# A change to a kernel

A Trainium2 kernel in raw Bass. Each change is traced through the code before it is run; then its result is given, and at the end why.

## The inputs

The reference program's inputs, by name, type and shape:

~~~text
x: float32 [64, 64, 512]
itok_B_0_6: int32 [64]
L0_cond_W: float32 [512, 512]
L0_cond_A: float32 [8, 16, 512]
L0_cond_Bm: float32 [8, 512, 16]
L0_cond_scalings: float32 [8]
L0_ffn_Wsh_up: float32 [2, 512, 256]
L0_ffn_Wsh_down: float32 [2, 256, 512]
L0_ffn_Wrt_up: float32 [16, 512, 256]
L0_ffn_Wrt_down: float32 [16, 256, 512]
L0_ffn_W_router: float32 [512, 16]
~~~

## The kernel

This version passes the check below. Parts that the changes do not touch are left out, as marked.

~~~python
from contextlib import ExitStack
import concourse.bass as bass
from concourse import mybir
F32 = mybir.dt.float32
BF16 = mybir.dt.bfloat16
F16 = mybir.dt.float16
I32 = mybir.dt.int32
U32 = mybir.dt.uint32
ALU = mybir.AluOpType
ACT = mybir.ActivationFunctionType
AX_X = mybir.AxisListType.X
RMAX = bass.bass_isa.ReduceOp.max
P = 128
B, S, H = 64, 64, 512
TOK = B * S
HK = H // P
D = 256
DM = D // P
E_SH, E_RT = 2, 16
K_TOP = 2
N_AD, RANK = 8, 16
AR = N_AD * RANK
assert AR == P
CHUNK = 256
NT = CHUNK // P
NB = CHUNK // S
NC = TOK // CHUNK
TT = TOK // P
EM = E_SH * DM
EARLY = 6
LATE = NC - EARLY
AHEAD = range(EARLY + 2, EARLY + 6)
NJ = (TOK * K_TOP + E_RT * (P - 1)) // P
# ... lines 34 to 40 stand in the diff
WE = 2 * (WU + WD)
SPLITS = 2 * (E_RT + 1)
A_HALF = NC // 2
SCALED = LIN_W, LIN_A, SH_UP, SH_DN, RT_UP, RT_DN, C_EARLY, C_ALL = range(8)
SH_FIRST, SH_REST, ROUTED = range(3)
# ... lines 46 to 48 left out
HEAD = 2 * (TOP + 1) + H.bit_length() - 1 - (TOP + 1)
assert EARLY == NC - EARLY - 4 and EARLY <= A_HALF and NC % 4 == 0 and NC == E_RT and EM == HK and NG == 8
def adaln_moe_kernel(nc, xT, x_rows, idx, WT, AT, BmT, scal, sh_up, sh_dn, rt_w, w_r, out):
    ctx = ExitStack()
    with ctx:
        def sb(name, shape, dt=F32):
            return ctx.enter_context(nc.sbuf_tensor(name, shape, dt))
        def sem(name):
            return ctx.enter_context(nc.semaphore(name))
        def sems(name, n=2):
            return [sem(f"{name}{s}") for s in range(n)]
        xc_dram = nc.dram_tensor("xc_dram", [TOK, H], F32, kind="Internal").ap()
        xcT_dram = nc.dram_tensor("xcT_dram", [NC, P, HK * CHUNK], F32, kind="Internal").ap()
        s_dram = nc.dram_tensor("s_dram", [TOK, H], F32, kind="Internal").ap()
        r_dram = nc.dram_tensor("r_dram", [NJ * P, H], F32, kind="Internal").ap()
        shw = sb("shw", [P, E_SH, WE], F16)
        rtw = sb("rtw", [P, E_RT + 1, WE], F16)
        def arrived(e):
            return rtw[:, bass.ds(e, 1), :].rearrange("p a n -> p (a n)").bitcast(F32)
        w_place, a_place = 13, 14
        w_in = arrived(w_place).rearrange("p (k h) -> p k h", k=HK)
        at_in = arrived(a_place)[:, 0:HK * AR].rearrange("p (k r) -> p k r", k=HK)
        spare = rtw[:, E_RT, :].bitcast(F32)
        condT_in = spare[:, 0:HK * CHUNK]
        xres = spare[:, HK * CHUNK:].rearrange("p (t h) -> p t h", t=NT)
# ... lines 74 to 80 stand in the diff
        tmp = sb("tmp", [P, EM * CHUNK])
        mid = [tmp[:, s * D:(s + 1) * D] for s in range(2)]
        xp = [v[:].bitcast(F16).rearrange("p (a k t) -> p a k t", a=2, k=HK) for v in (tmp, arena)]
        midT = [tmp[:, (2 + s) * D:(3 + s) * D].bitcast(F16).rearrange("p (a m t) -> p a m t", a=2, m=DM) for s in range(2)]
        region = sb("region", [P, HK * H + HK * AR + H + HK * E_RT])
        def carve(sizes):
            at, views = 0, []
            for shape, dt in sizes:
                n = 1
                for d in shape:
                    n *= d
                words = n * (4 if dt is F32 else 2) // 4
                v = region[:, at:at + words]
                at += words
                if dt is not F32:
                    v = v.bitcast(dt)
                if len(shape) == 2:
                    v = v.rearrange("p (a b) -> p a b", a=shape[0])
                if len(shape) == 3:
                    v = v.rearrange("p (a b c) -> p a b c", a=shape[0], b=shape[1])
                views.append(v)
            assert at <= HK * H + HK * AR + H + HK * E_RT
            return views
        wt, at_, bmt, wr = carve([((2, HK, H), F16), ((2, HK, AR), F16), ((H,), F32), ((HK, E_RT), F32)])
        acc0, acc1, pref = carve([((TT, E_RT), F32)] * 3)
# ... lines 106 to 113 stand in the diff
            return late[:, bass.ds(c * NT * H, n * NT * H)].rearrange("p (t h) -> p t h", h=H)
        def routed_row(slot, r, t):
            at = ((NC + slot * K_TOP + r) * NT + t) * H
            return late[:, at:at + H]
        ident = sb("ident", [P, P])
        lower = sb("lower", [P, P], BF16)
        ones = sb("ones", [P, P], BF16)
        iota_p = xam[1][:].bitcast(F16).rearrange("p (l n) -> p l n", n=GRP // 2)
        iota_e = sb("iota_e", [P, E_RT])
        tok_no = sb("tok_no", [P, TT], F16)
        part_i = sb("part_i", [P, 1], I32)
        part_f = sb("part_f", [P, 1])
        ad_i = sb("ad_i", [P, 1], I32)
# ... lines 127 to 129 left out
        idx_b = sb("idx_b", [P, B], I32)
# ... lines 131 to 134 left out
        best_i_c = [sb(f"best_i_c{s}", [P, NT, 8], U32) for s in range(2)]
# ... lines 136 to 143 left out
        hi_i, lo_i = [arena[:, at + n * K_TOP * TT:at + (n + 1) * K_TOP * TT].bitcast(I32)
                      .rearrange("p (r t) -> p r t", r=K_TOP) for n in range(2)]
        at += 2 * K_TOP * TT
        hi_f, lo_f = [arena[:, at + n * K_TOP * TT // 2:at + (n + 1) * K_TOP * TT // 2].bitcast(F16)
                      .rearrange("p (r t) -> p r t", r=K_TOP) for n in range(2)]
        cnt_i = sb("cnt_i", [P, E_RT], I32)
        tiles_i = sb("tiles_i", [P, E_RT], I32)
# ... lines 151 to 154 left out
        pos = sb("pos", [P, K_TOP, TT], I32)
        past = sb("past", [P, E_RT])
        tile_col = sb("tile_col", [P, 1])
        tile_e = sb("tile_e", [1, NJ_ALL // 2, 4], I32)
        tok = sb("tok", [P, NJ_ALL], I32)
# ... lines 160 to 163 left out
        expo = sb("expo", [P, len(SCALED)], I32)
        neg_expo = sb("neg_expo", [P, len(SCALED)], I32)
        scale = sb("scale", [P, len(SCALED)], I32)
        unscale = sb("unscale", [P, len(SCALED)], I32)
# ... lines 168 to 170 left out
        x_expo = [sb(f"x_expo{s}", [P, 1], I32) for s in range(2)]
        x_unscale = [sb(f"x_unscale{s}", [P, 1], I32) for s in range(2)]
        x_scale = [sb(f"x_scale{s}", [P, 1], I32) for s in range(2)]
        un_cond = [sb(f"un_cond{s}", [P, 1]) for s in range(2)]
# ... lines 175 to 186 stand in the diff
            sem("lot_max_ready"), sem("lot_sum_ready"), sem("largest_ready"), sem("reduced"), sem("scale_ready"), sem("un_ready"))
        w_half, w_split, c_chunk_ready = sem("w_half"), sem("w_split"), sem("c_chunk_ready")
# ... lines 189 to 195 stand in the diff
        lin_half, lin_split = sem("lin_half"), sem("lin_split")
        x_max_found, x_max_ready, x_reduced = sem("x_max_found"), sem("x_max_ready"), sem("x_reduced")
        x_expo_ready, x_scale_ready = sem("x_expo_ready"), sem("x_scale_ready")
        x_half, x_split = sem("x_half"), sem("x_split")
        act_loaded, act_used = sems("act_loaded"), sem("act_used")
        xa_ready, xam_ready = sem("xa_ready"), sem("xam_ready")
        cond_ready, rows_ready = sem("cond_ready"), sem("rows_ready")
        xpose_ready, condT_ready = sem("xpose_ready"), sem("condT_ready")
        rows_stored, condT_stored = sems("rows_stored"), sems("condT_stored")
        logit_ready, logit_copied, best_ready = sem("logit_ready"), sem("logit_copied"), sem("best_ready")
        place_found, top_ready = sem("place_found"), sem("top_ready")
        onehot_ready, prefix_ready = sem("onehot_ready"), sem("prefix_ready")
        shifted_ready, exp_ready = sem("shifted_ready"), sem("exp_ready")
        tile_col_ready, tile_row_ready = sem("tile_col_ready"), sem("tile_row_ready")
        place_ready, place_used, sorted_ready = sem("place_ready"), sem("place_used"), sem("sorted_ready")
        up_ready, gelu_ready = sem("up_ready"), sem("gelu_ready")
# ... lines 212 to 219 stand in the diff
        rrow_stored = sems("rrow_stored")
        y_loaded, e_loaded, c_r_loaded = sems("y_loaded"), sems("e_loaded"), sems("c_r_loaded", 4)
        half_weighed, weighed, e_half_weighed, e_weighed = (
            sem("half_weighed"), sem("weighed"), sem("e_half_weighed"), sem("e_weighed"))
        out_stored, e_stored = sem("out_stored"), sem("e_stored")
        block = ctx.enter_context(nc.Block())
        def flat(ap):
            return ap.rearrange("p k t -> p (k t)")
        def chunk_rows(dram, c):
            return dram[bass.ds(c * CHUNK, CHUNK), :].rearrange("(t p) h -> p t h", p=P)
        def chunk_T(dram, c):
# ... lines 231 to 236 stand in the diff
            return region[:, HK * H:HK * H + HK * CHUNK] if c % 2 == 0 and c < EARLY else condT_in
        def late_condT(s, c=None):
            if c in AHEAD:
                return (arena[:], xres.rearrange("p t h -> p (t h)"),
                        *[v[:].rearrange("p t h -> p (t h)") for v in rows])[c - AHEAD[0]]
            at = (NC + 4 * K_TOP + s) * NT * H
            return late[:, at:at + HK * CHUNK]
        def late_tmp(s):
            at = (NC + 4 * K_TOP + 2) * NT * H
            return late[:, at:at + EM * CHUNK] if s else tmp[:]
# ... lines 247 to 253 left out
        def _(sp):
# ... lines 255 to 273 left out
            def store_cond(c, s):
                sp.wait_ge(rows_ready, NT * c + NT)
                sp.dma_start(chunk_rows(xc_dram, c), rows[s][:]).then_inc(rows_stored[s], 16)
                sp.wait_ge(condT_ready, NT * c + NT)
                sp.dma_start(chunk_T(xcT_dram, c), flat(hid[s][:])).then_inc(condT_stored[s], 16)
# ... lines 279 to 296 left out
            with sp.Fori(E_RT // 4 - 1, A_HALF - 2) as i:
# ... lines 298 to 319 left out
            def store_early_sums(c):
                sp.wait_ge(shared_ready, NT * c + NT)
                sp.dma_start(chunk_rows(s_dram, c), rows[c % 2][:]).then_inc(rows_stored[c % 2], 16)
                if c + 1 < EARLY:
                    load_x(c + 1)
            sp.wait_ge(cond_ready, TT)
            for c in range(2, 5):
                next_condT(c)
            store_early_sums(0)
            next_condT(5)
# ... lines 330 to 337 stand in the diff
            for c in AHEAD:
                if c >= AHEAD[2]:
                    sp.wait_ge(rows_stored[c % 2], 16 * (A_HALF + EARLY // 2))
                sp.dma_start(late_condT(c % 2, c), chunk_T(xcT_dram, c)).then_inc(ahead_loaded, 16)
# ... lines 342 to 351 stand in the diff
                sp.wait_ge(actT_ready, 2 * i + s + 1)
                if 2 * i + s + 2 not in AHEAD:
                    load_condT(2 * i + s + 2, s, late_condT(s))
                sp.wait_ge(y_loaded[s], 16 * (i - EARLY // 2 + 1))
# ... lines 356 to 362 left out
            sp.wait_ge(r_dn_ready, NJ)
# ... lines 364 to 376 left out
            def store_early(k, n):
                sp.wait_ge(e_weighed, k + n)
                sp.dma_start(out[k * CHUNK:(k + n) * CHUNK, :].rearrange("(t p) h -> p t h", p=P),
# ... lines 380 to 397 left out
        def _(pool):
# ... lines 399 to 403 left out
            nc.gpsimd.memset(ident[:], 0.0).then_inc(masks, 1)
# ... lines 405 to 407 left out
            nc.gpsimd.affine_select(out=ident[:], in_=ident[:], compare_op=ALU.not_equal, fill=1.0, base=0,
# ... lines 409 to 420 left out
            for c in range(2, NC):
                x_reduce(c, c % 2)
                if c == NC // 2 + 1:
                    reduce_max(3, RT_UP, C_ALL)
            reduce_max(4, C_ALL, C_ALL + 1)
            pool.wait_ge(onehot_ready, 1)
            nc.gpsimd.iota(iota_j, [[1, NJ_ALL], [0, GRP]], base=0, channel_multiplier=0,
                           allow_small_or_imprecise_dtypes=True).then_inc(sort_iotas, 1)
            nc.gpsimd.iota(iota_p, [[1, P], [0, GRP // 2]], base=0, channel_multiplier=0,
                           allow_small_or_imprecise_dtypes=True).then_inc(sort_iotas, 1)
# ... lines 431 to 454 stand in the diff
                for r in range(K_TOP):
                    for t in range(NT):
                        n = c * NT + t
                        nc.gpsimd.indirect_dma_start(
                            out=routed_row(slot, r, t), out_offset=None, in_=r_dram,
                            in_offset=bass.IndirectOffsetOnAxis(ap=pos[:, r, n:n + 1].bitcast(U32), axis=0),
                        ).then_inc(c_r_loaded[slot], 16)
            pool.wait_ge(r_dn_ready, NJ)
            for s in range(2):
                pool.wait_ge(rrow_stored[s], 16 * (NJ_2 + 1 - s))
# ... lines 465 to 476 left out
        def _(act):
            def high(dst, src, n):
                nc.scalar.activation(dst, src, ACT.Copy, scale=col(scale, n).bitcast(F32)).then_inc(w_half, 1)
            def high_shared(u):
                part, place, n = shared_w(u)
                nc.scalar.activation(part(0), place, ACT.Copy, scale=col(scale, n).bitcast(F32)).then_inc(w_half, 1)
            def high_routed(e):
                act.wait_ge(w_split, 2 * e + 1)
                high(rtw[:, bass.ds(e, 1), UP_HI:UP_HI + WU].rearrange("p a n -> p (a n)"), arrived(e + 1)[:, 0:WU], RT_UP)
                act.wait_ge(w_split, 2 * e + 2)
                high(rtw[:, bass.ds(e, 1), DN_HI:DN_HI + WD].rearrange("p a n -> p (a n)"), arrived(e + 1)[:, WU:], RT_DN)
            def high_condT(c, s, n=C_ALL, early=False, place=None):
# ... lines 489 to 496 left out
                src, by = place or (early_condT(c) if early else late_condT(s, c)), col(scale, n).bitcast(F32)
                nc.scalar.activation(actT[s][:, 0], by_block(src), ACT.Copy, scale=by).then_inc(condT_half, 1)
            def lot_sums(e):
# ... lines 500 to 504 left out
                for u in range(2):
                    place = rtw[:, 0, u * WU:(u + 1) * WU] if e > 5 else shw[:, u, DN_LO:DN_LO + WD]
                    last = nc.scalar.activation(place, arrived(e + 1)[:, u * WU:(u + 1) * WU], ACT.Abs,
                                                accum_out=lot_max[:, u, e:e + 1])
                last.then_inc(lot_sum_ready, 1)
            def high_linear(dst, src, n):
                nc.scalar.activation(dst, src, ACT.Copy, scale=col(scale, n).bitcast(F32)).then_inc(lin_half, 1)
            def high_x(c, s):
                act.wait_ge(x_scale_ready, c - 1)
                act.wait_ge(act_used, c - 1)
                nc.scalar.activation(xp[s][:, 0], act_in[s][:], ACT.Copy, scale=x_scale[s][:].bitcast(F32)).then_inc(x_half, 1)
# ... lines 516 to 583 left out
            with act.Fori(A_HALF // 2 + 1, A_HALF - 1) as i:
# ... lines 585 to 588 left out
            def gelus(c, s, n=SH_REST, early=False, blocks=range(EM)):
# ... lines 590 to 594 left out
                for em in blocks:
                    act.wait_ge(up_ready, EM * c + em + 1)
                    nc.scalar.activation(place[:, em * CHUNK:(em + 1) * CHUNK], UP[em % 2][:, 0:CHUNK], ACT.Gelu,
                                         scale=col(un_up, n)).then_inc(gelu_ready, 1)
            def high_hid(c, s, n=SH_REST, early=False):
# ... lines 600 to 602 left out
                else:
                    act.wait_ge(down_ready, NT * c - NT)
                act.wait_ge(gelu_ready, EM * c + EM)
                nc.scalar.activation(hidT[s][:, 0], by_block(place), ACT.Copy, scale=col(to_mid, n)).then_inc(hid_half, 1)
# ... lines 607 to 623 left out
                high_hid(c, c % 2, SH_FIRST, early=True)
                if c + 2 < EARLY:
                    high_condT(c + 2, c % 2, C_EARLY, early=True)
            act.wait_ge(un_ready, 3)
# ... lines 628 to 657 stand in the diff
            r_rows(NJ - 1, NJ_2, 0)
            def late_step(c, s):
                gelus(c + 1, 1 - s)
# ... lines 661 to 666 stand in the diff
            for c in range(EARLY + 2, NC - 2):
                late_step(c, c % 2)
            gelus(NC - 1, 1)
            high_hid(NC - 1, 1)
        @block.vector
        def _(dve):
# ... lines 673 to 682 left out
            link(nc.vector.tensor_scalar(mask[:], idx_b[:], ad_f[:], sc_col[:], ALU.is_equal, ALU.mult))
            def mask_xa(c, s):
                dve.wait_ge(xa_ready, c + 1)
                nc.vector.tensor_tensor(
                    xam[s][:].rearrange("p (b t) -> p b t", b=NB), XA[:, 0:CHUNK].rearrange("p (b t) -> p b t", b=NB),
                    mask[:, bass.ds(c * NB, NB)].unsqueeze(2).to_broadcast([P, NB, S]), ALU.mult,
                ).then_inc(xam_ready, 1)
            def top(c, s):
# ... lines 691 to 693 left out
                nc.vector.tensor_copy(lg[:, bass.ds(c * NT, NT), :], lg_c[s][:])
# ... lines 695 to 697 left out
                nc.vector.tensor_copy(best[:, bass.ds(c * NT, NT), :], best_c[s][:, :, 0:K_TOP])
# ... lines 699 to 701 left out
                nc.vector.tensor_copy(chosen[:, :, bass.ds(c * NT, NT)],
                                      best_i_c[s][:, :, 0:K_TOP].rearrange("p t r -> p r t")).then_inc(top_ready, 1)
            def row_max(c, s):
                dve.wait_ge(rows_ready, NT * c + NT)
                nc.vector.tensor_reduce(c_chunk[:, bass.ds(c, 1)], rows[s][:].rearrange("p t h -> p (t h)"), AX_X, ALU.max,
                                        apply_absolute_value=True).then_inc(c_chunk_ready, 1)
            def lot_maxima(at):
                e = 4 * at[0] + at[1]
                dve.wait_ge(w_loaded[e], 16)
                nc.vector.tensor_reduce(lot_max[:, :, bass.ds(e, 1)].rearrange("p u a -> p (u a)"),
# ... lines 712 to 720 left out
            def result_scales(n, c, up, dn):
# ... lines 722 to 724 left out
                nc.vector.scalar_tensor_tensor(col(un_dn, n), col(un_up, n), float(1 << HEAD), col(unscale, dn).bitcast(F32),
                                               ALU.mult, ALU.mult).then_inc(un_ready, 1)
            def low(dst, src, n, hi, half):
                dve.wait_ge(w_half, half)
                nc.vector.scalar_tensor_tensor(dst, src, col(scale, n).bitcast(F32), hi, ALU.mult, ALU.subtract).then_inc(w_split, 1)
# ... lines 730 to 740 left out
            def x_scales(c, s):
# ... lines 742 to 746 left out
                nc.vector.tensor_scalar(x_scale[s][:], x_expo[s][:], -1.0, float((TOP + 2 * BIAS) * EXP_ONE),
                                        ALU.mult, ALU.add).then_inc(x_scale_ready, 1)
            def x_low(c, s):
                dve.wait_ge(x_half, c - 1)
                nc.vector.tensor_tensor(un_cond[s][:], x_unscale[s][:].bitcast(F32), col(unscale, LIN_W).bitcast(F32), ALU.mult)
                nc.vector.scalar_tensor_tensor(xp[s][:, 1], act_in[s][:], x_scale[s][:].bitcast(F32), xp[s][:, 0],
                                               ALU.mult, ALU.subtract).then_inc(x_split, 1)
# ... lines 754 to 773 left out
            def low_linear(dst, src, n, hi, half):
                dve.wait_ge(lin_half, half)
                nc.vector.scalar_tensor_tensor(dst, src, col(scale, n).bitcast(F32), hi, ALU.mult, ALU.subtract).then_inc(lin_split, 1)
# ... lines 777 to 808 left out
            nc.vector.tensor_reduce(col(largest, C_EARLY), c_chunk[:, 0:EARLY], AX_X, ALU.max).then_inc(largest_ready, 1)
            scales(3, RT_UP, C_ALL)
            result_scales(SH_FIRST, C_EARLY, SH_UP, SH_DN)
            def low_condT(c, s, place=None, n=C_ALL):
                dve.wait_ge(condT_half, c + 1)
                nc.vector.scalar_tensor_tensor(actT[s][:, 1], by_block(place or late_condT(s, c)), col(scale, n).bitcast(F32),
                                               actT[s][:, 0], ALU.mult, ALU.subtract).then_inc(actT_ready, 1)
            def low_early(c):
                low_condT(c, c % 2, early_condT(c), C_EARLY if c < EARLY else C_ALL)
            def low_early_hid(c):
                dve.wait_ge(hid_half, c + 1)
                nc.vector.scalar_tensor_tensor(hidT[c % 2][:, 1], by_block(tmp[:]), col(to_mid, SH_FIRST),
                                               hidT[c % 2][:, 0], ALU.mult, ALU.subtract).then_inc(hid_ready, 1)
            def add_x(c, tiles=range(NT)):
# ... lines 823 to 825 left out
                for t in tiles:
                    dve.wait_ge(down_ready, NT * c + t + 1)
                    nc.vector.scalar_tensor_tensor(rows[s][:, t, :], DOWN[t][:], col(un_dn, SH_FIRST), xres[:, t, :],
                                                   ALU.mult, ALU.add).then_inc(shared_ready, 1)
# ... lines 830 to 849 left out
            nc.vector.tensor_reduce(col(largest, C_ALL), c_chunk[:], AX_X, ALU.max).then_inc(largest_ready, 1)
# ... lines 851 to 861 left out
            while d < TT:
                nc.vector.tensor_copy(dst[:, 0:d, :], src[:, 0:d, :])
                link(nc.vector.tensor_tensor(dst[:, d:, :], src[:, d:, :], src[:, :TT - d, :], ALU.add))
                if d == 2:
                    link(nc.vector.tensor_tensor(lg[:], lg[:], best[:, :, 0:1].to_broadcast([P, TT, E_RT]), ALU.subtract))
                    nc.vector.tensor_tensor(best[:, :, 1:2], best[:, :, 1:2], best[:, :, 0:1], ALU.subtract).then_inc(shifted_ready, 1)
# ... lines 868 to 900 left out
            def places(g):
# ... lines 902 to 913 left out
                nc.vector.tensor_tensor(in_val[s], in_val[s], tok_no[:, at].unsqueeze(1).to_broadcast([P, NJ_ALL, GRP]),
                                        ALU.mult).then_inc(place_ready, 1)
# ... lines 916 to 929 left out
            scales(4, C_ALL, C_ALL + 1)
            result_scales(SH_REST, C_ALL, SH_UP, SH_DN)
            result_scales(ROUTED, C_ALL, RT_UP, RT_DN)
# ... lines 933 to 935 left out
            nc.vector.tensor_scalar(tok[:], INV[:, 0:NJ_ALL], float(TOK // 2), None, ALU.add).then_inc(sorted_ready, 1)
            add_x(3, range(1))
            low_early(5)
            low_early_hid(4)
# ... lines 940 to 949 stand in the diff
                nc.vector.tensor_scalar(midT[s][:, 0], src, col(to_mid, ROUTED), None, ALU.mult).then_inc(midT_half, 1)
# ... lines 951 to 969 stand in the diff
            link(nc.vector.reciprocal(gate[:, 0, :], zsum[:]))
            link(nc.vector.tensor_tensor(gate[:, 1, :], gate[:, 0, :], best[:, :, 1], ALU.mult))
            def low_hid(c, s):
                dve.wait_ge(hid_half, c + 1)
                nc.vector.scalar_tensor_tensor(hidT[s][:, 1], by_block(late_tmp(s)), col(to_mid, SH_REST),
                                               hidT[s][:, 0], ALU.mult, ALU.subtract).then_inc(hid_ready, 1)
            def add_routed(c, r, slot, signal):
                for t in range(NT):
                    y = sum_rows(c)[:, t, :]
                    last = nc.vector.scalar_tensor_tensor(y, routed_row(slot, r, t), gate[:, r, bass.ds(c * NT + t, 1)], y,
                                                          ALU.mult, ALU.add)
                last.then_inc(signal, 1)
            def weigh(c, slot, m, n, half, done):
# ... lines 983 to 985 left out
                add_routed(c, 1, slot, done)
            def weigh_late(i, s, last=False):
                m = i - EARLY // 2 + 1
                dve.wait_ge(y_loaded[s], 16 * m)
                slot, nth = (2 + s, EARLY // 2 + 1) if last else (s, m)
                weigh(2 * i + s, slot, nth, 2 * i + s - EARLY + 1, half_weighed, weighed)
            def add_shared(c, first=False):
# ... lines 993 to 996 left out
                for t in range(NT):
                    dve.wait_ge(down_ready, NT * c + t + 1)
                    y = sum_rows(c)[:, t, :]
                    nc.vector.scalar_tensor_tensor(y, DOWN[t][:], col(un_dn, SH_REST), y, ALU.mult, ALU.add).then_inc(shared_ready, 1)
# ... lines 1001 to 1025 left out
        def _(pe):
            mm = nc.tensor.matmul
            PASSES = ((0, 0), (0, 1), (1, 0))
            def adapter_inputs(c, i, s, first=False, whole=False):
# ... lines 1030 to 1035 left out
                for k in range(HK):
                    for n, (ap, bp) in enumerate(PASSES[0:1] if whole else PASSES):
                        last = mm(XA[:, 0:CHUNK], at_in[:, k, :] if whole else at_[:, ap, k, :],
                                  act_in[s][:, k, :] if whole else xp[s][:, bp, k, :],
                                  start=(k == 0 and n == 0), stop=(k == HK - 1 and (whole or n == 2)))
                last.then_inc(xa_ready, 1)
            def cond_products(c, s, t, whole=False):
# ... lines 1043 to 1045 left out
                for k in range(HK):
                    for n, (ap, bp) in enumerate(PASSES[0:1] if whole else PASSES):
                        last = mm(COND[NT * s + t][:], act_in[s][:, k, at] if whole else xp[s][:, ap, k, at],
                                  w_in[:, k, :] if whole else wt[:, bp, k, :], start=(k == 0 and n == 0), stop=False)
                if t == NT - 1:
                    last.then_inc(act_used, 1)
            def adapter_products(c, s):
                pe.wait_ge(xam_ready, c + 1)
                for t in range(NT):
                    mm(COND[NT * s + t][:], xam[s][:, t * P:(t + 1) * P], bmt, start=False, stop=True).then_inc(cond_ready, 1)
            def cond_transposes(c, s, first=False):
                for t in range(NT):
# ... lines 1058 to 1060 left out
                    for k in range(HK):
                        last = nc.tensor.transpose(XPOSE[t][:, k * P:(k + 1) * P], rows[s][:, t, k * P:(k + 1) * P], ident[:])
                    last.then_inc(xpose_ready, 1)
            def router_products(c, s, first=False):
# ... lines 1065 to 1067 left out
                for t in range(NT):
                    for k in range(HK):
                        last = mm(LOGIT[:, t * E_RT:(t + 1) * E_RT], hid[s][:, k, t * P:(t + 1) * P], wr[:, k, :],
                                  start=(k == 0), stop=(k == HK - 1))
                last.then_inc(logit_ready, 1)
# ... lines 1073 to 1091 left out
            def prefix_products():
                pe.wait_ge(onehot_ready, 1)
                mm(PRE[:], lower[:], oh_sum[:].rearrange("p t e -> p (t e)"), start=True, stop=True)
                mm(TOT[:], ones[:], oh_sum[:].rearrange("p t e -> p (t e)"), start=True, stop=True).then_inc(prefix_ready, 1)
            def tile_expert_product():
                pe.wait_ge(tile_col_ready, 1)
                mm(TILE_E[0:1, 0:NJ_ALL + 2], tile_col[:], ident[:, 0:NJ_ALL + 2], start=True, stop=True).then_inc(tile_row_ready, 1)
            def inversion_products(g):
                pe.wait_ge(place_ready, g + 1)
                for n in range(GRP):
                    last = mm(INV[:, 0:NJ_ALL], in_part[g % 2][:, :, n], in_val[g % 2][:, :, n],
                              start=(g == 0 and n == 0), stop=(g == NG - 1 and n == GRP - 1))
                last.then_inc(place_used, 1)
            def shared_up(i, s, first=False, blocks=range(EM)):
                c = 2 * i + s
                pe.wait_ge(actT_ready, c + 1)
                for em in blocks:
# ... lines 1109 to 1111 left out
                    for k in range(HK):
                        for n, (wp, xp) in enumerate(PASSES):
                            w0 = (UP_HI, UP_LO)[wp] + k * D + m * P
                            last = mm(UP[em % 2][:, 0:CHUNK], shw[:, e, w0:w0 + P], actT[s][:, xp, k, :],
                                      start=(k == 0 and n == 0), stop=(k == HK - 1 and n == 2))
                    last.then_inc(up_ready, 1)
            def shared_down(i, s, first=False, tiles=range(NT)):
                c = 2 * i + s
                pe.wait_ge(hid_ready, c + 1)
                for t in tiles:
                    if not first:
                        pe.wait_ge(shared_ready, NT * c - NT + t + 1)
                    for em in range(EM):
                        for n, (xp, wp) in enumerate(PASSES):
                            w0 = (DN_HI, DN_LO)[wp] + em % DM * H
                            last = mm(DOWN[t][:], hidT[s][:, xp, em, t * P:(t + 1) * P], shw[:, em // DM, w0:w0 + H],
                                      start=(em == 0 and n == 0), stop=(em == EM - 1 and n == 2))
                    last.then_inc(down_ready, 1)
# ... lines 1130 to 1139 left out
            shared_down(0, 0, first=True, tiles=range(1))
            shared_up(0, 1, blocks=range(3, EM))
            shared_down(0, 0, first=True, tiles=range(1, NT))
            for t in range(NT):
                shared_up(1, 0, blocks=range(2 * t, 2 * t + 2))
                shared_down(0, 1, tiles=range(t, t + 1))
# ... lines 1146 to 1150 left out
            for t in range(NT):
                shared_down(1, 0, tiles=range(t, t + 1))
                inversion_products(2 + t)
            for t in range(NT):
                shared_up(2, 0, blocks=range(2 * t, 2 * t + 2))
                inversion_products(4 + 2 * t)
                inversion_products(5 + 2 * t)
# ... lines 1158 to 1182 stand in the diff
                pe.wait_ge(r_gelu_ready, j + 1)
                if not first:
                    pe.wait_ge(midT_ready, j - 1)
                for m in range(DM):
                    last = nc.tensor.transpose(R_MT[s][:, m * P:(m + 1) * P], mid[s][:, m * P:(m + 1) * P], ident[:])
                last.then_inc(midT_psum, 1)
            def r_down(j, s, e, first=False):
                pe.wait_ge(midT_ready, j + 1)
                if not first:
                    pe.wait_ge(rrow_ready, j - 1)
                for m in range(DM):
                    for n, (xp, wp) in enumerate(PASSES):
                        w0 = (DN_HI, DN_LO)[wp] + m * H
                        last = mm(R_DN[s][:], midT[s][:, xp, m, :], rtw[:, bass.ds(e, 1), w0:w0 + H].rearrange("p a h -> p (a h)"),
                                  start=(m == 0 and n == 0), stop=(m == DM - 1 and n == 2))
                last.then_inc(r_dn_ready, 1)
# ... lines 1199 to 1238 stand in the diff
            r_down(NJ - 1, 0, e[2])
            shared_up(EARLY // 2, 0, blocks=range(1, EM))
            pe.wait_ge(rrow_ready, NJ)
            with pe.Fori(EARLY // 2, A_HALF - 1) as i:
                shared_up(i, 1)
                shared_down(i, 0)
                shared_up(i + 1, 0)
                shared_down(i, 1)
            shared_up(A_HALF - 1, 1)
            shared_down(A_HALF - 1, 0)
            shared_down(A_HALF - 1, 1)
def kernel(x, itok_B_0_6, L0_cond_W, L0_cond_A, L0_cond_Bm, L0_cond_scalings, L0_ffn_Wsh_up, L0_ffn_Wsh_down,
# ... lines 1251 to 1257 left out
    a = np.asarray(L0_cond_A).reshape(AR, H)
    arrays = {
        "xT": np.ascontiguousarray(x.reshape(NC, CHUNK, HK, P).transpose(0, 3, 2, 1)).reshape(NC, P, HK * CHUNK),
        "x_rows": np.ascontiguousarray(x.reshape(TOK, H)),
        "idx": np.asarray(itok_B_0_6),
        "WT": blocks(np.asarray(L0_cond_W).T, 1, HK, H)[:, 0],
        "AT": blocks(a.T, 1, HK, AR)[:, 0],
        "BmT": np.ascontiguousarray(np.asarray(L0_cond_Bm).transpose(0, 2, 1)).reshape(AR, H),
        "scal": np.repeat(np.asarray(L0_cond_scalings), RANK).reshape(AR, 1),
        "sh_up": blocks(L0_ffn_Wsh_up, E_SH, HK, D).reshape(P, E_SH * WU),
        "sh_dn": blocks(L0_ffn_Wsh_down, E_SH, DM, H).reshape(P, E_SH * WD),
        "rt_w": np.concatenate([blocks(L0_ffn_Wrt_up, E_RT, HK, D).reshape(P, E_RT, WU),
                                blocks(L0_ffn_Wrt_down, E_RT, DM, H).reshape(P, E_RT, WD)], axis=2),
# ... lines 1271 to 1276 left out
    out = nc.dram_tensor("out", [TOK, H], F32, kind="ExternalOutput").ap()
    adaln_moe_kernel(nc, *args, out)
    r = run_bass_kernel_spmd(nc, [arrays], core_ids=[0])
    return r.results[0]["out"].reshape(B, S, H)
~~~

## The check

Each version is built for the chip and then run in the instruction-level simulator with its race detector on. The run must end, and the outputs must be finite and agree with the reference within bounds. A version can fail by a data race, a semaphore race, a deadlock, NaN or inf, wrong values, a read of memory that it has not written, or a refusal by the build. The simulator fills memory that was never written with NaN and refuses most reads of bytes that still belong to an earlier tile.

## Change 1, to the kernel above

~~~diff
--- before.py
+++ after.py
@@ -34,7 +34,12 @@
 NJ_2 = NJ // 2
 NJ_ALL = NJ + 1
 assert NJ % 2 == 1
+assert NJ % 6 == 1
 GRP = 8
+RING = 3
+TURN = 2 * RING
+FIRST = RING + 1
+TURNS = NJ // TURN
 NG = TT // GRP * K_TOP
 WU, WD = HK * D, DM * H
 UP_HI, UP_LO, DN_HI, DN_LO = 0, WU, 2 * WU, 2 * WU + WD
@@ -74,7 +79,8 @@
         act_in = [sb(f"act_in{s}", [P, HK, CHUNK]) for s in range(2)]
         rows = [sb(f"rows{s}", [P, NT, H]) for s in range(2)]
         hid = [sb(f"hid{s}", [P, HK, CHUNK]) for s in range(2)]
-        xam = [sb(f"xam{s}", [P, CHUNK]) for s in range(2)]
+        xam_both = sb("xam", [P, 2 * CHUNK])
+        xam = [xam_both[:, s * CHUNK:(s + 1) * CHUNK] for s in range(2)]
         actT = [v[:].rearrange("p k t -> p (k t)").bitcast(F16).rearrange("p (a k t) -> p a k t", a=2, k=HK) for v in act_in]
         hidT = [v[:].rearrange("p k t -> p (k t)").bitcast(F16).rearrange("p (a k t) -> p a k t", a=2, k=EM) for v in hid]
         arena = sb("arena", [P, HK * CHUNK])
@@ -106,8 +112,12 @@
         inv_bufs = carve([((P, GRP), F16), ((NJ_ALL, GRP), F16)] * 2 + [((NJ_ALL, GRP), F16)])
         in_part, in_val, iota_j = inv_bufs[0:4:2], inv_bufs[1:4:2], inv_bufs[4]
         assert (2 * GRP * P + 3 * GRP * NJ_ALL) // 2 <= HK * H
-        routed_bufs = carve([((H,), F32), ((2, HK, P), F16), ((H,), F32)] * 2)
-        xg, xgT, rrow = routed_bufs[0::3], routed_bufs[1::3], routed_bufs[2::3]
+        routed_bufs = carve([((H,), F32)] * RING + [((2, H), F16)] * 2 + [((H,), F32)])
+        xg = routed_bufs[0:RING]
+        xh = routed_bufs[RING:RING + 2] + [xam_both[:].bitcast(F16).rearrange("p (a h) -> p a h", a=2)]
+        halves = [v[:].rearrange("p k t -> p (k t)")[:, n * H:(n + 1) * H] for v in hid for n in range(2)]
+        xgT = [v.bitcast(F16).rearrange("p (a k t) -> p a k t", a=2, k=HK) for v in halves[0:RING]]
+        rrow = [routed_bufs[RING + 2], halves[RING]]
         late = rtw[:].rearrange("p e n -> p (e n)").bitcast(F32)
         assert (NC + 4 * K_TOP) * NT * H + (2 * HK + EM) * CHUNK <= E_RT * WE // 2
         def sum_rows(c, n=1):
@@ -175,12 +185,12 @@
         w_to_a = sb("w_to_a", [P, 1])
         def col(v, n):
             return v[:, n:n + 1]
-        slot_idx = [sb(f"slot_idx{s}", [P, 1], I32) for s in range(2)]
+        slot_idx = [sb(f"slot_idx{s}", [P, 1], I32) for s in range(RING)]
         bank = [ctx.enter_context(nc.psum_tensor(f"bank{i}", [P, 512], F32)) for i in range(8)]
         XA, COND, XPOSE, LOGIT = bank[0], bank[1:3] + bank[6:8], bank[3:5], bank[5]
         PRE, TOT, INV, TILE_E = bank[6], bank[7], bank[0], bank[5]
         UP, DOWN = bank[1:3], bank[3:5]
-        R_XT, R_UP, R_MT, R_DN = [bank[0], bank[5]], bank[6:8], bank[2:0:-1], bank[3:5]
+        R_UP, R_MT, R_DN = bank[6:8], bank[2:0:-1], bank[3:5]
         w_adapters, w_mask, w_cond, w_shared = sem("w_adapters"), sem("w_mask"), sem("w_cond"), sem("w_shared")
         w_loaded = sems("w_loaded", E_RT)
         lot_max_ready, lot_sum_ready, largest_ready, reduced, scale_ready, un_ready = (
@@ -189,7 +199,7 @@
         ahead_loaded = sem("ahead_loaded")
         condT_loaded, condT_half, actT_ready = sems("condT_loaded"), sem("condT_half"), sem("actT_ready")
         hid_half, hid_ready = sem("hid_half"), sem("hid_ready")
-        xgT_half, midT_half = sem("xgT_half"), sem("midT_half")
+        xh_half, midT_half = sem("xh_half"), sem("midT_half")
         iotas, masks, consts = sem("iotas"), sem("masks"), sem("consts")
         sort_iotas, val_found = sem("sort_iotas"), sem("val_found")
         v_step = sem("v_step")
@@ -212,8 +222,8 @@
         down_ready, shared_ready = sem("down_ready"), sem("shared_ready")
         x_loaded = sem("x_loaded")
         idx_first, idx_ready = sem("idx_first"), sem("idx_ready")
-        xg_loaded = sems("xg_loaded")
-        xgT_psum, xgT_ready = sem("xgT_psum"), sem("xgT_ready")
+        xg_loaded = sems("xg_loaded", RING)
+        xh_first, xh_ready, xgT_loaded = sem("xh_first"), sem("xh_ready"), sems("xgT_loaded", RING)
         r_up_ready, r_gelu_ready = sem("r_up_ready"), sem("r_gelu_ready")
         midT_psum, midT_ready = sem("midT_psum"), sem("midT_ready")
         r_dn_ready, rrow_ready = sem("r_dn_ready"), sem("rrow_ready")
@@ -231,6 +241,8 @@
             return dram[bass.ds(c, 1)].rearrange("a p n -> p (a n)")
         def tile_rows(dram, n):
             return dram[bass.ds(n * P, P), :]
+        def turn(i, m):
+            return TURN * i + m, m % RING, 2 * i + m // RING
         def early_condT(c):
             if c == 0:
                 return tmp[:]
@@ -330,8 +342,23 @@
             for c in range(1, 3):
                 store_early_sums(c)
             next_condT(EARLY)
-            for c in range(3, EARLY):
-                store_early_sums(c)
+            def transpose_x(i, m, done=None):
+                j, r, n = turn(i, m)
+                if isinstance(i, int) and j < RING:
+                    sp.wait_ge(down_ready, NT * EARLY - NT if m < 2 else NT * EARLY)
+                sp.wait_ge(sorted_ready, 1)
+                if isinstance(i, int) and j < FIRST:
+                    sp.wait_ge(xh_first, j + 1)
+                else:
+                    sp.wait_ge(xh_ready, done)
+                sp.dma_start_transpose(xgT[r].rearrange("p a k t -> p (a k) t"),
+                                       xh[r].rearrange("p a h -> p (a h)")).then_inc(xgT_loaded[r], 16)
+            store_early_sums(3)
+            transpose_x(0, 0)
+            transpose_x(0, 1)
+            store_early_sums(4)
+            transpose_x(0, 2)
+            store_early_sums(5)
             next_condT(EARLY + 1)
             sp.wait_ge(sorted_ready, 1)
             sp.wait_ge(shared_ready, NT * EARLY)
@@ -342,10 +369,20 @@
             def store_r(j, s):
                 sp.wait_ge(rrow_ready, j + 1)
                 sp.dma_start(tile_rows(r_dram, j), rrow[s]).then_inc(rrow_stored[s], 16)
-            with sp.Fori(0, NJ_2) as i:
-                for s in range(2):
-                    store_r(2 * i + s, s)
-            store_r(NJ - 1, 0)
+            def move_step(i, m):
+                j = TURN * i + m
+                if not (isinstance(i, int) and j == 0):
+                    store_r(j - 1, (m - 1) % 2)
+                transpose_x(i + (m + RING) // TURN, (m + RING) % TURN, j)
+            for m in range(TURN):
+                move_step(0, m)
+            with sp.Fori(1, TURNS - 1) as i:
+                for m in range(TURN):
+                    move_step(i, m)
+            for m in range(NJ - RING - TURN * (TURNS - 1)):
+                move_step(TURNS - 1, m)
+            for j in range(NJ - RING - 1, NJ):
+                store_r(j, j % 2)
             def load_y(c, s):
                 sp.dma_start(sum_rows(c), chunk_rows(x_rows, c)).then_inc(y_loaded[s], 16)
             def late_loads(i, s):
@@ -431,24 +468,26 @@
             pool.wait_ge(sorted_ready, 1)
             for s in range(2):
                 pool.wait_ge(rows_stored[s], 16 * A_HALF)
-            def gather(i, s, first):
-                j = 2 * i + s
+            def gather(i, m):
+                j, r, n = turn(i, m)
+                first = isinstance(i, int) and j < 2 * RING + 1
                 copied = idx_first if first else idx_ready
                 if not first:
-                    pool.wait_ge(xgT_psum, j - 1)
-                nc.gpsimd.tensor_copy(slot_idx[s][:], tok[:, bass.ds(j, 1)]).then_inc(copied, 1)
+                    pool.wait_ge(xh_ready, j - RING - FIRST + 1)
+                elif j >= RING:
+                    pool.wait_ge(xh_first, j - RING + 1)
+                nc.gpsimd.tensor_copy(slot_idx[r][:], tok[:, bass.ds(j, 1)]).then_inc(copied, 1)
                 pool.wait_ge(sorted_ready, 1)
-                pool.wait_ge(copied, j + 1 if first else j - 1)
+                pool.wait_ge(copied, j + 1 if first else j - 2 * RING)
                 nc.gpsimd.indirect_dma_start(
-                    out=xg[s], out_offset=None, in_=xc_dram,
-                    in_offset=bass.IndirectOffsetOnAxis(ap=slot_idx[s][:].bitcast(U32), axis=0),
-                ).then_inc(xg_loaded[s], 16)
-            for s in range(2):
-                gather(0, s, True)
-            with pool.Fori(1, NJ_2) as i:
-                for s in range(2):
-                    gather(i, s, False)
-            gather(NJ_2, 0, False)
+                    out=xg[r], out_offset=None, in_=xc_dram,
+                    in_offset=bass.IndirectOffsetOnAxis(ap=slot_idx[r][:].bitcast(U32), axis=0),
+                ).then_inc(xg_loaded[r], 16)
+            for m in range(TURN + 1):
+                gather(0, m)
+            with pool.Fori(1, TURNS) as i:
+                for m in range(TURN):
+                    gather(i, m + 1)
             def gather_back(c, slot, used=None, before=0):
                 if used is not None:
                     pool.wait_ge(used, before)
@@ -628,30 +667,37 @@
             def r_gelu(j, s):
                 act.wait_ge(r_up_ready, j + 1)
                 nc.scalar.activation(mid[s], R_UP[s][:, 0:D], ACT.Gelu, scale=col(un_up, ROUTED)).then_inc(r_gelu_ready, 1)
-            def r_high(j, s):
-                act.wait_ge(xgT_psum, j + 1)
-                nc.scalar.activation(xgT[s][:, 0], R_XT[s][:].rearrange("p (k t) -> p k t", k=HK), ACT.Copy,
-                                     scale=col(scale, C_ALL).bitcast(F32)).then_inc(xgT_half, 1)
+            def r_high(i, m):
+                j, r, n = turn(i, m)
+                act.wait_ge(xg_loaded[r], 16 * (n + 1))
+                if not (isinstance(i, int) and j < RING):
+                    act.wait_ge(xgT_loaded[r], 16 * n)
+                nc.scalar.activation(xh[r][:, 0], xg[r], ACT.Copy, scale=col(scale, C_ALL).bitcast(F32)).then_inc(xh_half, 1)
             def r_rows(j, i, s, first=False):
                 if not first:
                     act.wait_ge(rrow_stored[s], 16 * i)
                 act.wait_ge(r_dn_ready, j + 1)
                 nc.scalar.activation(rrow[s], R_DN[s][:], ACT.Copy, scale=col(un_dn, ROUTED)).then_inc(rrow_ready, 1)
-            def r_step(j, i, s, first=False):
-                r_gelu(j, s)
-                r_high(j + 2, s)
-                if not (first and j == 0):
-                    r_rows(j - 1, i - 1 + s, 1 - s, first and j < 3)
+            def r_step(i, m):
+                j = TURN * i + m
+                r_gelu(j, m % 2)
+                r_high(i + (m + RING) // TURN, (m + RING) % TURN)
+                if not (isinstance(i, int) and j == 0):
+                    r_rows(j - 1, RING * i + (m - 1) // 2, (m - 1) % 2, isinstance(i, int) and j < 3)
             r_high(0, 0)
             high_condT(EARLY, 0, early=True)
-            r_high(1, 1)
-            for j in range(4):
-                r_step(j, j // 2, j % 2, first=True)
-            with act.Fori(2, NJ_2 - 1) as i:
-                for s in range(2):
-                    r_step(2 * i + s, i, s)
-            r_step(NJ - 3, NJ_2 - 1, 0)
+            r_high(0, 1)
+            r_high(0, 2)
+            for m in range(TURN):
+                r_step(0, m)
+            with act.Fori(1, TURNS - 1) as i:
+                for m in range(TURN):
+                    r_step(i, m)
+            for m in range(NJ - RING - TURN * (TURNS - 1)):
+                r_step(TURNS - 1, m)
             high_condT(EARLY + 1, 1, place=early_condT(EARLY + 1))
+            r_gelu(NJ - RING, (NJ - RING) % 2)
+            r_rows(NJ - RING - 1, (NJ - RING - 1) // 2, (NJ - RING - 1) % 2)
             for j in range(NJ - 2, NJ):
                 r_gelu(j, j % 2)
                 r_rows(j - 1, (j - 1) // 2, (j - 1) % 2)
@@ -661,6 +707,7 @@
                 high_condT(c + 2, s)
                 high_hid(c + 1, 1 - s)
             gelus(EARLY, 0)
+            act.wait_ge(rrow_stored[1], 16 * NJ_2)
             high_hid(EARLY, 0)
             for s in range(2):
                 late_step(EARLY + s, s)
@@ -940,10 +987,12 @@
             add_x(3, range(1, NT))
             low_early_hid(5)
             add_x(4, range(1))
-            def low_xgT(j, s):
-                dve.wait_ge(xgT_half, j + 1)
-                nc.vector.scalar_tensor_tensor(xgT[s][:, 1], R_XT[s][:].rearrange("p (k t) -> p k t", k=HK),
-                                               col(scale, C_ALL).bitcast(F32), xgT[s][:, 0], ALU.mult, ALU.subtract).then_inc(xgT_ready, 1)
+            def low_x(i, m):
+                j, r, n = turn(i, m)
+                first = isinstance(i, int) and j < FIRST
+                dve.wait_ge(xh_half, j + 1)
+                nc.vector.scalar_tensor_tensor(xh[r][:, 1], xg[r], col(scale, C_ALL).bitcast(F32), xh[r][:, 0],
+                                               ALU.mult, ALU.subtract).then_inc(xh_first if first else xh_ready, 1)
             def split_midT(j, s):
                 dve.wait_ge(midT_psum, j + 1)
                 src = R_MT[s][:, 0:D].rearrange("p (m t) -> p m t", m=DM)
@@ -951,19 +1000,22 @@
                 dve.wait_ge(midT_half, j + 1)
                 nc.vector.scalar_tensor_tensor(midT[s][:, 1], src, col(to_mid, ROUTED), midT[s][:, 0],
                                                ALU.mult, ALU.subtract).then_inc(midT_ready, 1)
-            low_xgT(0, 0)
+            low_x(0, 0)
             add_x(4, range(1, NT))
-            low_xgT(1, 1)
+            low_x(0, 1)
+            low_x(0, 2)
             add_x(5)
             low_early(EARLY)
-            with dve.Fori(0, NJ_2 - 1) as i:
-                for s in range(2):
-                    low_xgT(2 * i + s + 2, s)
-                    split_midT(2 * i + s, s)
-            low_xgT(NJ - 1, 0)
-            split_midT(NJ - 3, 0)
+            def split_step(i, m):
+                low_x(i + (m + RING) // TURN, (m + RING) % TURN)
+                split_midT(TURN * i + m, m % 2)
+            with dve.Fori(0, TURNS - 1) as i:
+                for m in range(TURN):
+                    split_step(i, m)
+            for m in range(NJ - RING - TURN * (TURNS - 1)):
+                split_step(TURNS - 1, m)
             low_condT(EARLY + 1, 1, early_condT(EARLY + 1))
-            for j in range(NJ - 2, NJ):
+            for j in range(NJ - RING, NJ):
                 split_midT(j, j % 2)
             dve.wait_ge(exp_ready, 1)
             link(nc.vector.tensor_reduce(zsum[:], lg[:], AX_X, ALU.add))
@@ -1158,25 +1210,20 @@
             shared_down(1, 1)
             shared_up(2, 1)
             shared_down(2, 0)
-            def r_transpose_x(j, i, s, first=False):
-                pe.wait_ge(xg_loaded[s], 16 * (i + 1))
-                if not first:
-                    pe.wait_ge(xgT_ready, j - 1)
-                for k in range(HK):
-                    last = nc.tensor.transpose(R_XT[s][:, k * P:(k + 1) * P], xg[s][:, k * P:(k + 1) * P], ident[:])
-                last.then_inc(xgT_psum, 1)
             def r_experts(i):
                 return nc.values_load_multi_w_load_instructions(
                     tile_e[0:1, bass.ds(i, 1), 0:4].rearrange("p a m -> p (a m)"), engines=(mybir.EngineType.PE,), min_val=0, max_val=E_RT - 1,
                     skip_runtime_bounds_check_because="a count of experts, cut off at the last one by the vector engine")[1]
-            def r_up(j, s, e, first=False):
-                pe.wait_ge(xgT_ready, j + 1)
+            def r_up(i, m, e, first=False):
+                j, r, n = turn(i, m)
+                s = m % 2
+                pe.wait_ge(xgT_loaded[r], 16 * (n + 1))
                 if not first:
                     pe.wait_ge(r_gelu_ready, j - 1)
                 for k in range(HK):
                     for n, (xp, wp) in enumerate(PASSES):
                         w0 = (UP_HI, UP_LO)[wp] + k * D
-                        last = mm(R_UP[s][:, 0:D], xgT[s][:, xp, k, :], rtw[:, bass.ds(e, 1), w0:w0 + D].rearrange("p a d -> p (a d)"),
+                        last = mm(R_UP[s][:, 0:D], xgT[r][:, xp, k, :], rtw[:, bass.ds(e, 1), w0:w0 + D].rearrange("p a d -> p (a d)"),
                                   start=(k == 0 and n == 0), stop=(k == HK - 1 and n == 2))
                 last.then_inc(r_up_ready, 1)
             def r_transpose_mid(j, s, first=False):
@@ -1199,40 +1246,31 @@
             pe.wait_ge(w_split, SPLITS)
             pe.wait_ge(sorted_ready, 1)
             pe.wait_ge(gelu_ready, EM * EARLY)
-            def r_round(i, first=False):
-                e = r_experts(i)
-                for s in range(2):
-                    j = 2 * i + s
-                    r_down(j, s, e[s], first)
-                    r_transpose_mid(j + 1, 1 - s, first and s == 0)
-                    r_up(j + 2, s, e[2 + s])
-                    r_transpose_x(j + 4, i + 2, s)
-            for s in range(2):
-                r_transpose_x(s, 0, s, first=True)
-                shared_down(2, 1, tiles=range(s, s + 1))
+            def r_round(i, m, e, first=False):
+                j, s = TURN * i + m, m % 2
+                r_down(j, s, e[s], first)
+                r_transpose_mid(j + 1, 1 - s, first and m == 0)
+                r_up(i + (m + 2) // TURN, (m + 2) % TURN, e[2 + s])
+            def r_turn(i, first=False):
+                for m in range(0, TURN, 2):
+                    e = r_experts(RING * i + m // 2)
+                    r_round(i, m, e, first and m == 0)
+                    r_round(i, m + 1, e, first and m == 0)
+            shared_down(2, 1)
             e = r_experts(0)
             r_up(0, 0, e[0], first=True)
-            r_transpose_x(2, 1, 0)
             r_transpose_mid(0, 0, first=True)
-            r_up(1, 1, e[1], first=True)
-            r_transpose_x(3, 1, 1)
+            r_up(0, 1, e[1], first=True)
             pe.wait_ge(shared_ready, NT * EARLY)
-            for i in range(2):
-                r_round(i, first=(i == 0))
-            with pe.Fori(2, NJ_2 - 2) as i:
-                r_round(i)
-            e = r_experts(NJ_2 - 2)
-            r_down(NJ - 5, 0, e[0])
-            r_transpose_mid(NJ - 4, 1)
-            r_up(NJ - 3, 0, e[2])
-            r_transpose_x(NJ - 1, NJ_2, 0)
-            r_down(NJ - 4, 1, e[1])
-            r_transpose_mid(NJ - 3, 0)
-            r_up(NJ - 2, 1, e[3])
+            r_turn(0, first=True)
+            with pe.Fori(1, TURNS - 1) as i:
+                r_turn(i)
+            for m in range(0, TURN - 2, 2):
+                e = r_experts(RING * (TURNS - 1) + m // 2)
+                r_round(TURNS - 1, m, e)
+                r_round(TURNS - 1, m + 1, e)
             e = r_experts(NJ_2 - 1)
-            r_down(NJ - 3, 0, e[0])
-            r_transpose_mid(NJ - 2, 1)
-            r_up(NJ - 1, 0, e[2])
+            r_round(TURNS - 1, TURN - 2, e)
             r_down(NJ - 2, 1, e[1])
             r_transpose_mid(NJ - 1, 0)
             shared_up(EARLY // 2, 0, blocks=range(1))
~~~

### Trace

1. Hunks in order.
 - Constants: RING=3, TURN=6, FIRST=4, TURNS=NJ//6, plus an assert on NJ.
 - `xam_both` replaces the two `xam` tensors.
 - `routed_bufs` is carved anew. xg has three slots and xh three (the third in xam_both). xgT lies in three halves of `hid`. rrow[0] is in region, rrow[1] in the last half of hid[1].
 - slot_idx has three; R_XT (banks 0 and 5) is gone.
 - Semaphores: xh_half replaces xgT_half. xgT_psum and xgT_ready give way to xh_first, xh_ready and xgT_loaded[3]; xg_loaded grows to three.
 - SP: `transpose_x` and `move_step`, peeled and looped.
 - Pool: gathers run in a ring of three.
 - ACT: r_high reads xg in SBUF; r_step is regrouped, and a rrow_stored[1] wait precedes high_hid(EARLY, 0).
 - DVE: low_x, split_step.
 - PE: r_transpose_x is removed, and r_up waits on xgT_loaded.

2. Numbers. NJ = (8192 + 16*127)//128 = 10224//128 = 79. 79%2 = 1 and 79%6 = 1, so both asserts hold. NJ_2 = 39, TURNS = 13. NC = 16, NT = 2, HK = EM = 4, EARLY = 6, TT = 32.

3. Does the carve fit? It takes 3*512 + 2*512 + 512 = 3072 words, and region has 2048+512+512+64 = 3136. Offsets: xg 0/512/1024, xh[0] 1536, xh[1] 2048, rrow[0] 2560. xam_both is 512 words, or 1024 F16, which matches (2, 512). iota_p uses xam[1]: 256 words, 512 F16, 128 by 4, as before.

4. Does a gather or split destroy live sorting data? inv_bufs covers 0..1984 and iota_p covers half of xh[2]. Gathers wait `sorted_ready`, which DVE increments after reading INV, the product of all those buffers. xh[2] is first written by r_high(0,2) after xg_loaded[2], behind that gather. This overlap is ordered.

5. The early condT of chunk 4 sits at region 2048..3072, over xh[1] and rrow[0]. xh[1] is first written by r_high(0,1), after high_condT(6, 0) on ACT. That call's waits are in lines left out. The old xgT[1] occupied the same words and was written at the same place, so the exposure has not moved. No fault is shown here.

6. The aliases in hid. xgT[0] and xgT[1] are hid[0], last read early by chunk 4's down products: 5*NT = 10 on down_ready, and `NT * EARLY - NT` = 10. xgT[2] is in hid[1], read by chunk 5: 12 = NT*EARLY, as waited for m=2. rrow[1] is first written after r_dn_ready ≥ 2, behind shared_down(2,1) on PE, whose matmuls complete in order. At the end high_hid(6,0) follows gelus on up_ready, issued after r_up(78). The rrow[1] stores are the odd j from 1 to 77, 39 of them, matching `16 * NJ_2`.

7. Is the transpose legal and right? It is issued from SP, the dtype is F16, there are 128 partitions, and the destination is SBUF. The Trainium skill's DMA page asks for HWDGE, a 2-byte dtype, a partition count that is a multiple of 16 and a 32-byte-aligned SBUF destination. The source is [128, 1024]; the output [128, 8, 128] gives xgT[p,a,k,t] = xh[t,a,k*128+p], which is what r_up multiplies. The printed lines issue transposes only from SP, so there is one transposing stream. The skill does not give the builder's form for a 3-D output, and nothing printed contradicts it.

8. Does the opening hand-off progress? SP stores sums 3 (and loads x of 4), then transpose 0 waits down_ready 10 and xh_first 1. low_x(0,0) follows add_x(4, range(1)), whose x load is already issued. Transpose 1 waits xh_first 2, from low_x(0,1) after the rest of add_x(4). store_early_sums(4) then loads x of 5, and transpose 2 waits xh_first 3 and down_ready 12. low_x(0,2) stands before add_x(5). There is no cycle, and xgT_loaded[0..2] each reach 16.

9. Now the xh_first/xh_ready split. The producer:
`first = isinstance(i, int) and j < FIRST`
`.then_inc(xh_first if first else xh_ready, 1)`
Calls on DVE: low_x(0,0), low_x(0,1), low_x(0,2) have an int i and j = 0, 1, 2. xh_first becomes 3. The next low_x comes from `with dve.Fori(0, TURNS - 1) as i:` through `low_x(i + (m + RING) // TURN, (m + RING) % TURN)`. At m=0 this is low_x(i + 0, 3), with i the runtime loop value and not a Python int. So `first` is False for the whole body, trip 0 included. Tile j=3 increments xh_ready, not xh_first.

10. The consumers of j=3. SP's move_step(0, 0) is peeled with int 0: transpose_x(0 + 3//6, 3, 0) = transpose_x(0, 3, 0). There j = 3 < FIRST = 4, so it emits `sp.wait_ge(xh_first, j + 1)` = xh_first ≥ 4. Pool's gather(0, 6) has j = 6 < 7, so first is True, and it emits `xh_first, j - RING + 1` = 4. Both expect a fourth increment of xh_first.

11. Is there another incrementer of xh_first? The changed DVE code calls low_x only in the three explicit calls and in split_step. The split_step calls after the loop, split_step(TURNS - 1, m), are int but have j = 75 to 78, above FIRST, and go to xh_ready. xh_first is a new name and no other printed line increments it. It stays at 3.

12. Do the other constants agree with this reading? transpose_x for tile T ≥ 4 waits xh_ready ≥ T-3; that is right if tile 4 is the first counted there. gather j ≥ 7 waits j-6 for tile j-3, on the same assumption. In this code tile 3 is counted there as well, so every later count runs one ahead: transpose T could start after low_x(T-1), before its own low half. That would be a race, but SP has to pass the xh_first ≥ 4 wait first.

13. Simulated forward: gather(0,3) waits xh_first 1 and goes. r_high(0,3) in r_step(0,0) waits xg_loaded[0] = 32 and xgT_loaded[0] = 16, then runs. low_x(3) sets xh_ready = 1. SP stands at xh_first ≥ 4. PE computes r_up(0..2), then r_up(0,3) in r_round(0,1) waits `xgT_loaded[0]` ≥ 32, which only SP's stuck transpose can supply. ACT halts at r_gelu(3), or earlier at an r_high needing a second transpose: r_step(0,1) needs xgT_loaded[1] = 16, met; r_step(0,2) needs xgT_loaded[2] = 16, met. Pool issues gathers 4 and 5 and halts at gather 6. DVE halts at split_midT(3) or at xh_half of tile 6. Nothing can proceed.

14. Is there a race before the stall? Gather j=3..5 overwrites xg after low_x(j-3), itself after ACT's read (xh_half). slot_idx[r] is reused after its gather landed. r_high(3..5) overwrites xh after the first transposes landed. PSUM R_UP, R_MT and R_DN keep their old waits. rrow[0] and rrow[1] are first written once each behind r_dn_ready. None is unordered.

15. Weighing. The certain fault, on every schedule, is xh_first stopping at 3 while SP and Pool wait for 4. The xh_ready counts running one ahead would be a race, but they lie behind the stall. A refusal of the 3-D transpose form by the build remains a small unsupported possibility. The forecast is that the run never ends.

Verdict before the run: it deadlocks (chance of passing: 3 in 100).

### Result

The version deadlocked.

~~~text
DeadlockException: Deadlock detected!
simulate(): machine quiescent with 10 timeline(s) still parked — deadlock:
  The program has branches, so an instruction said to be still to come may never run.
  Core 0: PL is stuck at I-579 (TensorCopy, kernel.py:479): xh_first (Sem190) is 3 and must be >= 4. Everything found on this core that adds to it has run; DVE I-2580 (TensorScalarPtr, kernel.py:994) is the last in program order.
  Core 0: SP is stuck at I-261 (DmaTransposeAnt, kernel.py:354): xh_first (Sem190) is 3 and must be >= 4. Everything found on this core that adds to it has run; DVE I-2580 (TensorScalarPtr, kernel.py:994) is the last in program order.
  Core 0: ACT is stuck at I-1467 (Activation, kernel.py:669): r_up_ready (Sem195) is 3 and must be >= 4. PE I-4059 (Matmult, kernel.py:1226) would add 1, but comes 20 instructions after I-3999, where PE is stuck; 15 more instructions would add to it.
  Core 0: DVE is stuck at I-2633 (TensorScalarPtr, kernel.py:994): xh_half (Sem136) is 6 and must be >= 7. ACT I-1470 (Activation, kernel.py:675) would add 1, but comes 2 instructions after I-1467, where ACT is stuck; 12 more instructions would add to it.
  Core 0: PE is stu
~~~

## Trying a fix

Steps 9 to 11 found it. PL (kernel.py:479) is gather(0, 6) and SP (kernel.py:354) is transpose_x(0, 3, 0); both need xh_first 4 and see 3. A repair can count tile 3 on xh_first; peeling DVE's first turn does so and also realigns xh_ready.

~~~diff
--- before.py
+++ after.py
@@ -1010,5 +1010,7 @@
                 low_x(i + (m + RING) // TURN, (m + RING) % TURN)
                 split_midT(TURN * i + m, m % 2)
-            with dve.Fori(0, TURNS - 1) as i:
+            for m in range(TURN):
+                split_step(0, m)
+            with dve.Fori(1, TURNS - 1) as i:
                 for m in range(TURN):
                     split_step(i, m)
~~~

With an int 0, tile 3 takes xh_first to 4 and tile 4 is the first on xh_ready, as T - 3 in transpose_x and j - 6 in gather assume. The DVE still splits 79 tiles: 3, then 6, 66 and 4. Tile T's transpose follows r_up(T - 3) through r_gelu(T - 3) and r_high(T). The risk is a second fault in later turns or in the hid aliases, which the stall hid; the recount of the tails finds none. Chance of passing: 88 in 100.

The patched version passed the check.

The run confirms that the fourth `xh_first` increment ends the deadlock, and that no second fault shows in later turns or the `hid` aliases in the simulator; the patched version was not run on a chip. The patch cures the fault. It keeps the whole ring of three and gives up only compactness: six more steps are unrolled on DVE. FIRST = 3, with SP's and Pool's counts moved to match, is another place to mend.

## Why change 1 failed

The deciding rule comes from the code: a tile must be counted on the semaphore on which its consumers wait, and here a trace-time test on the index chooses that semaphore on each side. For tile 3 the test chose `xh_ready` on DVE and `xh_first` on SP and Pool. Before the change, `low_xgT` counted every tile on the one semaphore `xgT_ready`, so it did not matter which tiles each engine peeled. A chip would hang too, since no instruction can raise `xh_first` to 4; the Trainium skill's page "Debugging Trainium Hangs" lists unsatisfiable waits as a cause (chip not run).

The trace in hindsight. The forecast was right, and steps 9 to 11 decided it. Step 13 left DVE open, "halts at split_midT(3) or at xh_half of tile 6"; `split_step` calls `low_x` first, and the message shows the latter. Its ACT halt at `r_gelu(3)` is confirmed.

The second fault, `xh_ready` running one ahead (step 12), is sound arithmetic hidden behind the stall; the patched version does not have it. Step 5 rested on left-out lines. Step 7's doubt over the builder accepting the transpose is settled: the version was built and SP had already reached a later transpose, I-261.

To carry over. When a helper chooses a semaphore by `isinstance(i, int)`, check that the producer peels at least every tile that the consumers expect on the first semaphore (the engines need not peel equal numbers of tiles): list which tiles the producer runs with a Python index and compare the resulting count with the highest value the consumers wait for.
